# A change to a kernel

A Trainium2 kernel in raw Bass. Each change is traced through the code before it is run; then its result is given, and at the end why.

## The inputs

The reference program's inputs, by name, type and shape:

~~~text
L0_attn_x: float32 [32, 256, 128]
L0_attn_wq: float32 [128, 1024]
L0_attn_wk_down: float32 [128, 64]
L0_attn_wv_down: float32 [128, 64]
L0_attn_wk_up: float32 [32, 128]
L0_attn_wv_up: float32 [32, 128]
L0_attn_wo: float32 [1024, 128]
L0_ffn_switch_w: float32 [128, 8]
L0_ffn_switch_b: float32 [8]
L0_ffn_w1: float32 [8, 128, 512]
L0_ffn_b1: float32 [8, 512]
L0_ffn_w2: float32 [8, 512, 128]
L0_ffn_b2: float32 [8, 128]
L1_attn_w_qkv: float32 [384, 128]
L1_attn_w_out: float32 [128, 128]
L1_attn_b_out: float32 [128]
L1_ffn_w_gate: int32 [384, 128]
L1_ffn_w_up: int32 [384, 128]
L1_ffn_w_down: int32 [128, 384]
L2_attn_ln_gamma: float32 [128]
L2_attn_ln_beta: float32 [128]
L2_attn_W_in: float32 [128, 512]
L2_attn_b_in: float32 [512]
L2_attn_conv_w: float32 [256, 3]
L2_attn_conv_b: float32 [256]
L2_attn_W_delta: float32 [256, 256]
L2_attn_b_delta: float32 [256]
L2_attn_W_out: float32 [256, 128]
L2_attn_b_out: float32 [128]
L2_ffn_W1: float32 [8, 512, 128]
L2_ffn_b1: float32 [8, 512]
L2_ffn_W2: float32 [8, 128, 512]
L2_ffn_b2: float32 [8, 128]
L3_attn_w_in: float32 [256, 128]
L3_attn_b_in: float32 [256]
L3_attn_w_a: float32 [128, 1, 32]
L3_attn_b_a: float32 [128]
L3_attn_w_b: float32 [128, 1, 32]
L3_attn_b_b: float32 [128]
L3_attn_w_out: float32 [128, 256]
L3_attn_b_out: float32 [128]
L3_ffn_wqkv: float32 [2, 128, 1536]
L3_ffn_q_scale: float32 [2, 64]
L3_ffn_k_scale: float32 [2, 64]
L3_ffn_wo: float32 [2, 512, 128]
L3_ffn_ln_g: float32 [2, 128]
L3_ffn_ln_b: float32 [2, 128]
L3_ffn_w1: float32 [2, 128, 682]
L3_ffn_b1: float32 [2, 682]
L3_ffn_w2: float32 [2, 341, 128]
L3_ffn_b2: float32 [2, 128]
~~~

## The kernel

This version passes the check below. Parts that the changes do not touch are left out, as marked.

~~~python
import itertools
from contextlib import ExitStack
from dataclasses import dataclass
import numpy as np
import concourse.bass as bass
from concourse import mybir
F32 = mybir.dt.float32
I32 = mybir.dt.int32
U32 = mybir.dt.uint32
BF16 = mybir.dt.bfloat16
ALU = mybir.AluOpType
ACT = mybir.ActivationFunctionType
AX = mybir.AxisListType
P = 128
B, T = 32, 256
N = B * T
C = 512
ROUNDS = N // (2 * C)
# ... lines 19 to 21 left out
PRIME = 64
HEADS, N_KV, LAT = 8, 2, 32
EXPERTS, FF0 = 8, 512
FT0 = FF0 // P
TOK = N // P
# ... lines 27 to 32 left out
BLK = 32
class Step:
    def __init__(self, sem, by):
        self.sem, self.by, self.base, self.per = sem, by, by * PRIME, 0
        self.inc = (sem, by)
    def at(self, i, n=0):
        first = self.base + (n + 1) * self.by
        return (self.sem, i * (self.per * self.by) + first)
# ... lines 41 to 46 left out
            STEPS[name].base += (name in self.early) * per * STEPS[name].by
    def __exit__(self, *_):
        for name, per in self.per.items():
            STEPS[name].base += self.rounds * per * STEPS[name].by
            STEPS[name].per = 0
STEPS = {}
NUMBER = []
COMPUTE = [
    "mean", "centered", "squared", "variance", "deviation", "logged", "scaled", "normed", "copied",
    "projected", "freed_act", "freed_dve", "scores", "masked", "rowmax", "exps", "turned", "turned_sb",
    "mixed", "rowsum", "widened", "attended", "table", "sumsq", "rnorm", "straight", "crossed", "rotated", "unit",
    "up", "act_a", "act_b", "gated", "down", "silu", "weighed", "added", "prep", "prep_sb",
    "m1", "m2", "m3", "m4", "v1", "v2", "v3", "v4", "v5", "v6", "v7", "v8", "v9", "a1", "a2", "a3",
    "a4", "g1", "g2", "g3", "g4", "g5", "t_add", "first",
    "spread", "spread_sb", "q_ps", "q_sb", "k_ps", "k_sb", "v_ps", "v_sb", "o_ps", "o_sb",
    "v_mixed", "rawmax", "qt_ps", "qt_sb", "kt_ps", "kt_sb", "ot_ps", "ot_sb",
    "value_ps", "high_ps", "padded", "tapped", "convolved", "value", "gate_ps", "gate", "delta_ps", "tanh", "delta", "b_scan", "swept", "both", "fused", "gelu",
    "kv_ps", "k_exp", "k_relu", "q_exp", "q_relu", "k_phi", "q_phi", "heads_ps", "k_sum", "k_heads", "kv_heads", "num_ps",
    "den_ps", "den", "z_inv",
# ... lines 66 to 69 left out
def cols(i, u, width, parts=2):
    return bass.ds(i * (parts * width) + u * width, width)
def build(nc, a, out):
    ctx = ExitStack()
    with ctx:
# ... lines 75 to 78 left out
        for n in COMPUTE:
            STEPS[n] = Step(ctx.enter_context(nc.semaphore(n)), 1)
        for n in MOVES:
            STEPS[n] = Step(ctx.enter_context(nc.semaphore(n)), 16)
        for n in X_MOVES:
            STEPS[n] = Step(ctx.enter_context(nc.semaphore(n)), 16)
            STEPS[n].base = 0
        for n in POOL_MOVES:
            STEPS[n] = Step(ctx.enter_context(nc.semaphore(n)), 16)
            STEPS[n].base = 0
        m = {
# ... lines 90 to 92 left out
            "ident": keep("ident", [P, P]),
# ... lines 94 to 99 left out
        ps = ctx.enter_context(nc.psum_tensor("banks", [P, 8, C], F32))
# ... lines 101 to 123 left out
def on_chip(nc, mem):
    NUMBER.append(len(NUMBER))
    return lambda name, *shape, dt=F32: mem.enter_context(nc.sbuf_tensor(f"{name}_{NUMBER[-1]}", list(shape), dt))
def carve(area, *shapes):
    views, at = [], 0
# ... lines 129 to 136 left out
    S = STEPS
# ... lines 138 to 140 left out
def bank(ps, n, *shape):
    size = int(np.prod(shape))
    v = ps[:, n, 0:size]
    if len(shape) == 1:
        return v
    names = "abc"[:len(shape)]
    return v.rearrange(f"p ({' '.join(names)}) -> p {' '.join(names)}", **dict(zip(names[1:], shape[1:])))
def start(nc, m, a):
    S = STEPS
    with nc.Block() as block:
# ... lines 151 to 158 left out
        def _(pool):
            pool.memset(m["ident"][:], 0.0).then_inc(S["g1"].sem, 1)
# ... lines 161 to 169 left out
            for qb in range(2):
                pool.affine_select(out=m["causal"][:, qb, :], in_=m["causal"][:, qb, :], compare_op=ALU.is_ge,
                                   fill=NEG, base=qb * P, pattern=[[-1, T]], channel_multiplier=1)
                last = pool.affine_select(out=m["band"][:, qb, :], in_=m["band"][:, qb, :], compare_op=ALU.is_ge,
# ... lines 174 to 182 left out
def layer_norm(nc, ps, m, src, dst, ahead=(), clear=()):
    S, W = STEPS, 4
    R = N // (W * C)
    with ExitStack() as mem:
        buf = on_chip(nc, mem)
# ... lines 188 to 241 left out
def norm_pair(nc, ps, m, src, dst, dst2, gb):
    S, R, W = STEPS, 2 * ROUNDS, 4
    with ExitStack() as mem:
        buf = on_chip(nc, mem)
        rows, rows2 = buf("ln_rows", P, 3, W, P), buf("ln_rows2", P, 3, W, P)
        st, mv = buf("ln_stats", P, 2, 2, W, 6), buf("ln_moments", P, 2, R, W, 2)
        rs, shift = buf("ln_scale", P, 2, R, W), buf("ln_shift", P, R, W)
# ... lines 249 to 252 left out
        with Stage(1, mean=R, squared=R, variance=R, logged=R, deviation=R, centered=R, scaled=R, copied=R, normed=R // 2,
# ... lines 254 to 281 left out
            def _(dve):
                for n in range(R + 4):
                    if n < R:
                        dve.wait_ge(*S["mean"].at(0, n))
                        for t in range(W):
                            last = dve.bn_stats(st[:, 0, n % 2, t], ps[:, n % 3, t * P:(t + 1) * P])
                        last.then_inc(*S["squared"].inc)
                        dve.wait_ge(*S["squared"].at(0, n))
                        for t in range(W):
                            last = dve.bn_aggr(mv[:, 0, n, t], st[:, 0, n % 2, t])
# ... lines 292 to 297 left out
                    if 0 <= n - 2 < R:
                        c = n - 2
                        dve.wait_ge(*S["scaled"].at(0, c))
                        for t in range(W):
                            last = dve.bn_stats(st[:, 1, c % 2, t], rows[:, c % 3, t])
                        last.then_inc(*S["m3"].inc)
                        dve.wait_ge(*S["m3"].at(0, c))
                        for t in range(W):
                            last = dve.bn_aggr(mv[:, 1, c, t], st[:, 1, c % 2, t])
# ... lines 307 to 312 left out
            def _(act):
                act.preload_act_table_set("natural_log_exp_and_others")
                for n in range(R + 6):
# ... lines 316 to 320 left out
                    if 0 <= n - 1 < R:
# ... lines 322 to 326 left out
                        for t in range(W):
                            last = act.activation(rows[:, c % 3, t], ps[:, c % 3, t * P:(t + 1) * P], ACT.Identity,
# ... lines 329 to 346 left out
            def _(pool):
                for c in range(R):
# ... lines 349 to 351 left out
                    for t in range(W):
                        last = pool.tensor_scalar(rows2[:, c % 3, t], rows[:, c % 3, t], mv[:, 1, c, t, 0:1],
# ... lines 354 to 358 left out
def shift_in(pool, dst, src, i, u, width, free, parts=2, first=None):
    S = STEPS
    seqs = width // T
    pool.wait_ge(*free)
    pool.wait_ge(S["first"].sem, PRIME)
    for b in range(seqs):
        at = (i * (parts * width) + u * width if first is None else first) + b * T
        pool.tensor_copy(dst[0:64, b, :], src[0:64, bass.ds(at, T)])
        last = pool.tensor_copy(dst[64:128, b, 1:T], src[64:128, bass.ds(at, T - 1)])
# ... lines 368 to 372 left out
def written_out(rounds, lead, tail, body):
    for i in range(-lead, rounds + tail):
        body(i)
def there(i, n, per, rounds):
    return not isinstance(i, int) or 0 <= i * per + n < rounds * per
def first_layer(nc, ps, m, a):
    with ExitStack() as mem:
        buf = on_chip(nc, mem)
# ... lines 381 to 386 left out
        with ExitStack() as early:
            up_w, bias2 = on_chip(nc, early)("w1b1", P, EXPERTS, FF0 + FT0), on_chip(nc, early)("b2", P, EXPERTS, P)
            late = m["s"][:, N // 2:].rearrange("p (e f) -> p e f", e=EXPERTS)
            with ExitStack() as rows_mem:
                rows = on_chip(nc, rows_mem)("token_rows", P, TOK, P)
# ... lines 392 to 409 left out
def first_norm(nc, ps, m, a, r, w, rows, sorted_x):
    S, R = STEPS, ROUNDS * 2
    with ExitStack() as mem:
        buf = on_chip(nc, mem)
        xc, sq, sd = buf("ln_xc", P, 4, C), buf("ln_sq", P, 4, C), buf("ln_sd", P, 2, C)
        both, sb, zeros = buf("ident_switch", P, P + EXPERTS), buf("switch_b", P, EXPERTS), buf("zero_rows", P, 8, P)
# ... lines 416 to 426 left out
        with Stage(R, mean=1, centered=1, squared=1, variance=1, logged=1, deviation=1, normed=1, turned=1, turned_sb=1,
# ... lines 428 to 430 left out
                pool.tensor_copy(both[:, 0:P], m["ident"][:])
# ... lines 432 to 444 left out
            def _(pe):
                pe.wait_ge(S["g5"].sem, S["g5"].base + 1)
                for c in range(R + 4):
# ... lines 448 to 459 left out
                    if c >= 4:
                        pe.wait_ge(*S["normed"].at(c, -4))
                        pe.wait_ge(*S["v1"].at(c, -6))
                        for k in range(4):
                            b, at = tile_bank(c, k)
                            first = (c - 4) * C + k * P
                            mm = pe.matmul(ps[:, b, at:at + P + EXPERTS], m["xn"][:, first:first + P], both[:],
                                           start=True, stop=True)
                        mm.then_inc(*S["turned"].inc)
            @block.scalar
            def _(act):
                act.preload_act_table_set("natural_log_exp_and_others")
                for c in range(R + 2):
# ... lines 473 to 476 left out
                    if c >= 2:
# ... lines 478 to 482 left out
                        act.activation(sd[:, c % 2], sd[:, c % 2], ACT.Exp, scale=-0.5).then_inc(*S["deviation"].inc)
            @block.vector
            def _(dve):
                for c in range(R + 5):
# ... lines 487 to 491 left out
                    if 5 <= c:
# ... lines 493 to 495 left out
                        dve.wait_ge(*S["turned"].at(n, 0))
                        if n == 0:
                            dve.wait_ge(*early_in)
                        dve.tensor_copy(rows[:, 4 * n:4 * n + 4].rearrange("p (b k) d -> p b k d", b=2), got[:, :, :, 0:P])\
                            .then_inc(*S["turned_sb"].inc)
                        dve.tensor_tensor(r["lg"][:, 4 * n:4 * n + 4].rearrange("p (b k) e -> p b k e", b=2), got[:, :, :, P:],
                                          sb[:].unsqueeze(1).unsqueeze(1).to_broadcast([P, 2, 2, EXPERTS]), ALU.add)\
# ... lines 503 to 509 left out
        with Stage(1, prep=1, prep_sb=1), nc.Block() as block:
# ... lines 511 to 519 left out
            def _(dve):
                low, high, causal = slice(0, 64), slice(64, P), m["causal"]
                dve.tensor_scalar(w["hide"][low, 0], causal[low, 0, 0:P], -1e30, None, ALU.max)
                dve.tensor_scalar(w["hide"][low, 1], causal[low, 1, 64:64 + P], -1e30, None, ALU.max)
                dve.tensor_scalar(w["hide"][high, 0], causal[high, 0, 64:64 + P], -1e30, None, ALU.max)
                dve.tensor_scalar(w["hide"][high, 1], causal[high, 0, 0:P], -1e30, None, ALU.max)
                dve.tensor_copy(w["one"][:], m["ident"][:])
                for c in range(2):
                    dve.tensor_copy(w["wk"][:, c], wkd[:, c * LAT:(c + 1) * LAT].unsqueeze(1).to_broadcast([P, 4, LAT]))
                dve.wait_ge(*S["prep"].at(0, 0))
                dve.tensor_scalar(w["wq"][:].rearrange("p c l -> p (c l)"), ps[:, 0, 0:2 * P], float(P) ** -0.5, None,
                                  ALU.mult)
                dve.tensor_copy(w["wv"][:], bank(ps, 1, 2, P)).then_inc(*S["prep_sb"].inc)
def latent_attention(nc, ps, m, w, first_pair, pairs, move, weights):
    S = STEPS
    W = 3 * P
    with ExitStack() as mem:
        buf = on_chip(nc, mem)
# ... lines 538 to 590 stand in the diff
                                      wide[:, qb, c * P:(c + 1) * P], m["ident"][:])
            mm.then_inc(*S["spread"].inc)
        def pe_project(pe, i, n, w, name):
            for c in range(2):
                mm = pe.matmul(ps[:, 7, c * T:(c + 1) * T], w(c), xf[:, n % 2], start=True, stop=True)
            mm.then_inc(*S[name].inc)
        def pe_out(pe, i, n):
            pe.wait_ge(*S["attended"].at(i, n))
            for c in range(2):
                mm = pe.matmul(ps[:, 7, 0:T], wv[:, c], ot[:, c], start=(c == 0), stop=(c == 1))
            mm.then_inc(*S["o_ps"].inc)
        def pe_v(pe, i, n):
            for tb in range(2):
# ... lines 604 to 642 stand in the diff
                for i in range(-1, pairs + 1):
                    for u in range(2):
                        if here(i, u - 1, 2):
                            pool.wait_ge(*S["rowsum"].at(i, u - 1))
                            pool.wait_ge(*S["spread"].at(i, u - 2))
                            pool.tensor_copy(wide[:].rearrange("p q (h l) -> p (q h) l", l=LAT),
                                             rs[:].rearrange("p q h -> p (q h)").unsqueeze(2)
                                             .to_broadcast([P, 2 * HEADS, LAT])).then_inc(*S["widened"].inc)
                        if here(i, u + 2, 2):
                            at = (i * 2 + 2 * first_pair + u + 2) * T
                            pool.wait_ge(*S["v_ps"].at(i, u))
                            pool.tensor_copy(xf[:, u], m["xn"][:, at:at + T]).then_inc(*S["copied"].inc)
                        if here(i, u, 2):
                            for t in itertools.islice(tiles, TOK // (2 * pairs) - 1):
                                move(pool, t)
                            if here(i, u + 1, 2):
                                pool.wait_ge(*S["q_sb"].at(i, u + 1))
                            move(pool, next(tiles))
                pool.wait_ge(*S["moved0"].at(0, TOK - 1))
            @block.sync
            def _(sp):
                for dst, src in weights:
                    sp.dma_start(dst, src).then_inc(S["loaded"].sem, 16)
                sp.wait_ge(S["loaded"].sem, S["loaded"].base + 16 * len(weights))
# ... lines 667 to 744 stand in the diff
def route(nc, ps, r):
    S = STEPS
    E = EXPERTS
    with ExitStack() as mem:
        buf = on_chip(nc, mem)
        ints = buf("iotas_i", P, E + TOK + TILES + 8, dt=I32)
        nums = buf("iotas", P, E + TOK + TILES + 8)
        rank, starts, tile_no = nums[:, 0:E], nums[:, E:E + TOK], nums[:, E + TOK:]
        before, ones = buf("before", P, P), buf("ones", P, E * TOK)
        mx, oh, ex, big = buf("top", P, TOK), buf("chosen", P, TOK, E), buf("ex", P, TOK, E), buf("first_top", P, TOK)
        cnt, cum, pos = buf("count", P, E, TOK), buf("cum_count", P, E, TOK), buf("pos", P, E, TOK)
        ends, tiles, rows, adj = buf("row_ends", P, E + 1), buf("tile_ends", P, E + 1), buf("rows", P, E), buf("adj", P, E)
# ... lines 757 to 760 left out
        with Stage(1, v1=25, a1=1, m1=1), nc.Block() as block:
# ... lines 762 to 782 left out
            def _(act):
                act.wait_ge(*S["v1"].at(0, 1))
                act.activation(ex[:], lg[:], ACT.Exp).then_inc(*S["a1"].inc)
            @block.vector
            def _(dve):
                dve.wait_ge(S["g5"].sem, S["g5"].base + 2)
                done = S["v1"].inc
                dve.tensor_reduce(mx[:], lg[:], AX.X, ALU.max).then_inc(*done)
# ... lines 791 to 797 left out
                dve.tensor_reduce(big[:], oh[:], AX.X, ALU.max).then_inc(*done)
# ... lines 799 to 802 left out
                dve.tensor_reduce(mx[:], ex[:], AX.X, ALU.add).then_inc(*done)
                dve.wait_ge(*S["v1"].at(0, 5))
                dve.reciprocal(r["prob"][:], mx[:]).then_inc(*done)
                dve.wait_ge(*S["m1"].at(0, 0))
                dve.tensor_copy(cnt[:], bank(ps, 3, TOK, E).rearrange("p k e -> p e k")).then_inc(*done)
# ... lines 808 to 814 left out
                dve.tensor_tensor(rows[:], ends[:, 1:], ends[:, 0:E], ALU.subtract).then_inc(*done)
# ... lines 816 to 848 left out
    S = STEPS
    G, LAG = TILES // 4, 2
    with ExitStack() as mem:
        buf = on_chip(nc, mem)
        xs, xt, ys = buf("rows_in", P, 3, 4, P), buf("rows_turned", P, 2, C), buf("rows_out", P, 2, 4, P)
        w1, w2, hs = buf("w1b1_now", P, 2, FF0 + FT0), buf("w2b2_now", P, 4, FF0 + P), buf("hidden", P, 4, FT0, P)
        with Stage(1, turned=G, copied=G, up=TILES, gated=TILES, act_a=TILES, down=TILES, added=TILES, g1=TILES, g2=TILES,
                   fetched0=G // 3, fetched1=G // 3, fetched2=G // 3, stored0=G // 2, stored1=G // 2), nc.Block() as block:
# ... lines 857 to 928 left out
                    dve.tensor_copy(xt[:, g % 2], ps[:, 0]).then_inc(*S["copied"].inc)
# ... lines 930 to 946 left out
def gate_tokens(nc, ps, m, r, got):
    S, R = STEPS, ROUNDS * 2
    with ExitStack() as mem:
        gate = on_chip(nc, mem)("gate", P, 2, C)
        with Stage(R, silu=1, turned=1, weighed=1, added=1), nc.Block() as block:
            @block.scalar
            def _(act):
                act.preload_act_table_set("silu_and_others")
                for c in range(R):
                    for k in range(4):
                        t = 4 * c + k
                        last = act.activation(got[:, t], got[:, t], ACT.Silu, scale=r["prob"][:, t:t + 1])
# ... lines 959 to 982 left out
def linear_attention(nc, ps, m, weights, ahead):
    S, R = STEPS, 2 * ROUNDS
    KV_AT, Q_AT, HEADS_AT, DEN_AT, OUT_AT = 0, 2, 3, 5, 6
    with ExitStack() as mem:
        buf = on_chip(nc, mem)
        wq, wout, bout = weights
        blocks = buf("blocks", P, P)
# ... lines 990 to 1151 left out
    S, R = STEPS, 2 * ROUNDS
# ... lines 1153 to 1155 left out
        buf = on_chip(nc, mem)
# ... lines 1157 to 1238 left out
def scan_mixer(nc, ps, m, weights):
    S, R = STEPS, 2 * ROUNDS
    IT = INNER // P
    E = T + 1
    with ExitStack() as mem:
        buf = on_chip(nc, mem)
# ... lines 1245 to 1413 left out
    S = STEPS
# ... lines 1415 to 1417 left out
        buf = on_chip(nc, mem)
# ... lines 1419 to 1435 left out
                            sp.wait_ge(S["first"].sem, PRIME)
# ... lines 1437 to 1480 left out
HEAD = 10
def conv_weights(nc, mem, m, area, a):
    buf = on_chip(nc, mem)
    head = carve(area, (HEAD, 2, P))[0]
# ... lines 1485 to 1487 left out
    pairs = [(win, a["L3_attn_w_in"].rearrange("p (q e) -> p q e", q=2)),
             (wout, a["L3_attn_w_out"].rearrange("(q p) h -> p q h", p=P)),
             (bi[:], a["L3_attn_b_in"]), (bo[:], column(a["L3_attn_b_out"]))]
    W = 3 * BLK
# ... lines 1492 to 1504 left out
def conv_mixer(nc, ps, m, weights, ahead):
    S = STEPS
    SEQS, K = 16, T // BLK
    R = B // SEQS
    ZS, OUTS = SEQS, SEQS // 2
    CS = C // (SEQS * K)
    SETS = BLK // CS
    with ExitStack() as mem:
        buf = on_chip(nc, mem)
        head, rest, bi, bt, bo, win, wout = weights
# ... lines 1515 to 1567 left out
                        act.wait_ge(S["first"].sem, PRIME)
# ... lines 1569 to 1615 left out
def local_attention(nc, ps, m, weights, ahead, ffn_weights, after, out):
    S = STEPS
    QW = HEADS * DH
    R = TOK // 4
    with ExitStack() as mem:
        buf = on_chip(nc, mem)
        wqkv, wo, rope, qks = weights
        tab = buf("rope_scaled", P, 2, 4, DH)
        hide, one = buf("hide", P, 2, 2, P, dt=BF16), buf("ident_bf", P, P, dt=BF16)
# ... lines 1625 to 1627 left out
        qt, kt = buf("qt", P, 2, 4, P), buf("kt", P, 2, 4, T)
        va, vm = buf("v_tok", P, 4, QW), buf("v_mixed", P, QW)
        pr, pt = buf("probs", P, 2, HEADS, P), buf("probs_t", P, 2, C)
        nr, nm = buf("minus_raw", P, HEADS), buf("minus_max", P, 2, HEADS)
        sums, rs = buf("row_sums", P, 2, HEADS), buf("inv_sums", P, HEADS)
        o, ot = buf("attended_tok", P, QW), buf("ot", P, 4, P)
# ... lines 1634 to 1643 left out
        def here(i, n, per=4):
            return there(i, n, per, R)
# ... lines 1646 to 1660 left out
        def pe_scores(pe, i, k):
            tb, b0 = k % 2, 2 * (k % 2)
            pe.wait_ge(*S["qt_sb"].at(i, k))
            pe.wait_ge(*S["kt_sb"].at(i, k))
            pe.wait_ge(*S["exps"].at(i, 2 * (k - 2) + 1))
            for par in range(2):
                rows = slice(64 * par, 64 * par + 64)
                for w in range(2):
                    pe.matmul(bank(ps, b0 + par, 4, P)[64 * w:64 * w + 64], one[rows, rows],
                              hide[rows, tb, w:w + 1].to_broadcast([64, 4, P]), start=True, stop=False)
            keys = kt[:, k // 2].rearrange("p c (w t) -> p c w t", t=WINDOW)
            for c in range(4):
                for par in range(2):
                    rows = slice(64 * par, 64 * par + 64)
                    for w in range(2):
                        if tb == 0:
                            near = keys[rows, c, 0:2]
                        else:
                            near = keys[rows, c, 2:4] if w else keys[rows, c, 2:0:-1]
                        mm = pe.matmul(ps[64 * w:64 * w + 64, b0 + par, c * P:(c + 1) * P],
                                       qt[rows, k % 2, c, 64 * w:64 * w + 64], near, start=False, stop=(c == 3))
            mm.then_inc(*S["scores"].inc)
        def pe_turn(pe, i, k, h):
            pe.wait_ge(*S["exps"].at(i, 2 * k + h))
            pe.wait_ge(*S["turned_sb"].at(i, 2 * k + h - 1))
            for n in range(4):
                mm = pe.transpose(ps[:, 4, n * P:(n + 1) * P], pr[:, k % 2, 4 * h + n], m["ident"][:])
            mm.then_inc(*S["turned"].inc)
        def pe_mix(pe, i, k, h):
            tb = k % 2
            pe.wait_ge(*S["turned_sb"].at(i, 2 * k + h))
            if h == 0:
                pe.wait_ge(*S["attended"].at(i, k - 1))
                pe.wait_ge(*S["v_sb"].at(i, k))
                if tb:
                    pe.wait_ge(*S["v_mixed"].at(i, k // 2))
            for n in range(4):
                at = slice((4 * h + n) * DH, (4 * h + n + 1) * DH)
                for w in range(2):
                    mm = pe.matmul(ps[64 * w:64 * w + 64, 5, at], pt[:, h, n * P + 64 * w:n * P + 64 * w + 64],
                                   vm[:, at] if tb and not w else va[:, k % 4, at], start=True, stop=True)
            mm.then_inc(*S["mixed"].inc)
        def pe_project(pe, i, k, n, j, name):
            pe_free(pe, i, k, j)
            w = "qkv".index(name) * QW
            pe.wait_ge(*S["copied"].at(i, n // 2))
            pe.matmul(ps[:, misc(k, j)], hf[:, n // 2 % 2, 0, n % 2 * P:(n % 2 + 1) * P], wqkv[:, w:w + QW],
                      start=True, stop=True).then_inc(*S[name + "_ps"].inc)
# ... lines 1709 to 1719 left out
        per.update(copied=2, v_mixed=2, exps=8, turned=8, turned_sb=8, mixed=8)
# ... lines 1721 to 1749 left out
                def slot(i, k):
                    if here(i, k + 1):
                        heads = by_head(st[:, (k + 1) % 4, QW:])
                        pool.wait_ge(*S["rnorm"].at(i, k + 1))
                        pool.wait_ge(*S["rotated"].at(i, k + 1))
                        pool.tensor_tensor(heads, heads, rn[:, (k + 1) % 4, 8:].unsqueeze(2).to_broadcast([P, HEADS, DH]),
                                           ALU.mult).then_inc(*S["unit"].inc)
                    if here(i, k + 2):
                        pool.wait_ge(*S["q_sb"].at(i, k + 2))
                        pool.wait_ge(*S["k_sb"].at(i, k + 2))
                        pool.wait_ge(*S["rotated"].at(i, k))
                        cross(i, k, 0)
                        if here(i, k):
                            pool.wait_ge(*S["rowmax"].at(i, k))
                        cross(i, k, 1).then_inc(*S["crossed"].inc)
                    if k % 2 and here(i, k):
                        pool.wait_ge(*S["v_sb"].at(i, k))
                        pool.wait_ge(*S["mixed"].at(i, 2 * (k - 2) + 1))
                        if here(i, k + 1):
                            pool.wait_ge(*S["unit"].at(i, k + 1))
                        if here(i, k + 2):
                            pool.wait_ge(*S["crossed"].at(i, k + 2))
                        pool.tensor_copy(vm[0:64], va[0:64, k % 4])
                        pool.tensor_copy(vm[64:128], va[64:128, k % 4 - 1]).then_inc(*S["v_mixed"].inc)
                        pool.wait_ge(*S["v_mixed"].at(i, k // 2))
                    if k % 2 == 0 and here(i, k + 4):
                        first = (i * 2 + k // 2 + 2) * T
                        pool.wait_ge(*S["unit"].at(i, k + 1))
                        pool.wait_ge(*S["crossed"].at(i, k + 2))
                        shift_in(pool, hf[:, k // 2], m["xn"], i, 0, T, S["v_ps"].at(i, k + 1), first=first)
                        pool.wait_ge(*S["copied"].at(i, k // 2 + 2))
# ... lines 1781 to 1784 left out
                def slot(i, k):
                    if here(i, k):
                        pe_scores(pe, i, k)
                    if here(i, k + 1):
                        pe_turn_qk(pe, i, k, QT_AT, "qt")
                    if here(i, k - 3):
                        pe_free(pe, i, k, OUT_AT)
                        pe.wait_ge(*S["ot_sb"].at(i, k - 3))
                        for c in range(4):
                            mm = pe.matmul(ps[:, misc(k, OUT_AT), 0:P], wo[:, c], ot[:, c], start=(c == 0), stop=(c == 3))
                        mm.then_inc(*S["o_ps"].inc)
                    if here(i, k + 3):
                        pe_project(pe, i, k, k + 3, Q_AT, "q")
                    if here(i, k - 1):
                        pe_turn(pe, i, k - 1, 0)
                    if here(i, k + 1):
                        pe_turn_qk(pe, i, k, KT_AT, "kt")
                    if here(i, k + 3):
                        pe_project(pe, i, k, k + 3, K_AT, "k")
                    if here(i, k - 1):
                        pe_turn(pe, i, k - 1, 1)
                    if here(i, k + 1):
                        pe_project(pe, i, k, k + 1, V_AT, "v")
                    if here(i, k - 2):
                        pe_free(pe, i, k, OT_AT)
                        pe.wait_ge(*S["attended"].at(i, k - 2))
                        for c in range(4):
                            mm = pe.transpose(ps[:, misc(k, OT_AT), c * P:(c + 1) * P], o[:, c * P:(c + 1) * P],
                                              m["ident"][:])
                        mm.then_inc(*S["ot_ps"].inc)
                    if here(i, k - 1):
                        pe_mix(pe, i, k - 1, 0)
                        pe_mix(pe, i, k - 1, 1)
# ... lines 1818 to 1821 left out
                def exps(i, k, heads):
                    for head in heads:
                        c, par = divmod(head, 2)
                        last = act.activation(pr[:, k % 2, head], ps[:, 2 * (k % 2) + par, c * P:(c + 1) * P], ACT.Exp,
                                              scale=rn[:, k % 4, head:head + 1], bias=nm[:, k % 2, 4 * par + c:4 * par + c + 1],
                                              accum_out=sums[:, k % 2, head:head + 1])
                    return last
# ... lines 1829 to 1858 left out
                        exps(i, k, range(2, 4)).then_inc(*S["exps"].inc)
# ... lines 1860 to 1876 left out
                        exps(i, k, range(4, 8)).then_inc(*S["exps"].inc)
# ... lines 1878 to 1891 left out
                dve.tensor_copy(one[:], m["ident"][:]).then_inc(S["g5"].sem, 1)
                dve.wait_ge(S["g5"].sem, S["g5"].base + 3)
                def turned(i, k, h):
                    dve.wait_ge(*S["turned"].at(i, 2 * k + h))
                    dve.wait_ge(*S["mixed"].at(i, 2 * (k - 1) + h))
                    dve.tensor_copy(pt[:, h], ps[:, 4]).then_inc(*S["turned_sb"].inc)
# ... lines 1898 to 1922 left out
                        dve.wait_ge(S["first"].sem, PRIME)
# ... lines 1924 to 1954 left out
    buf = on_chip(nc, mem)
# ... lines 1956 to 1969 left out
def gelu_ffn(nc, ps, m, mem, weights, ready, LR, out, hs_home, h_home, rows_home, wide_home):
    S, R = STEPS, 2 * ROUNDS
    FT = 3
    OUT_AT, ROWS_AT, BACK_AT = 7, 0, 1
    GATE_AT, UP_AT = (3, 5), (4, 6)
    buf = on_chip(nc, mem)
    w1, w2, b1, b2, gb = weights
    hs, h, rows = carve(hs_home, (3, 2, T))[0], carve(h_home, (4, C))[0], carve(rows_home, (2, 4, P))[0]
    gg, hd, gate = carve(wide_home, (3, C), (3, C), (2, C))
    st, mv = buf("ln_stats", P, 2, 4, 6), buf("ln_moments", P, R, 4, 2)
    rs, shift = buf("ln_scale", P, R, 4), buf("ln_shift", P, R, 4)
# ... lines 1981 to 1997 left out
        pool.memset(hs[:], 0.0).then_inc(S["first"].sem, 1)
        pool.wait_ge(S["first"].sem, S["first"].base + 1)
# ... lines 2000 to 2186 left out
~~~

## The check

Each version is built for the chip and then run in the instruction-level simulator with its race detector on. The run must end, and the outputs must be finite and agree with the reference within bounds. A version can fail by a data race, a semaphore race, a deadlock, NaN or inf, wrong values, a read of memory that it has not written, or a refusal by the build. The simulator fills memory that was never written with NaN and refuses most reads of bytes that still belong to an earlier tile.

## Change 1, to the kernel above

~~~diff
--- before.py
+++ after.py
@@ -538,53 +538,55 @@
         wq, wk, wv, wvd, hide, one = (w[n] for n in ("wq", "wk", "wv", "wvd", "hide", "one"))
         xf = buf("xf", P, 2, T)
         qt, kt, v = buf("qt", P, 2, 2, T), buf("kt", P, 2, 2, T), buf("v_tok", P, 2, 2, N_KV * LAT)
-        pr, nm, pt = buf("probs", P, 2, 2, W), buf("minus_max", P, 2, 2, 2), buf("probs_t", P, 4, 2, W)
+        pr, nm, pt = buf("probs", P, 2, 4, W), buf("minus_max", P, 2, 2, 2, 2), buf("probs_t", P, 2, 4, W)
         sums, rs = buf("row_sums", P, 2, 2, HEADS), buf("inv_sums", P, 2, HEADS)
         wide = buf("inv_wide", P, 2, HEADS * LAT)
         rt, ot = buf("inv_spread", P, 2 * T), buf("ot", P, 2, T)
         def here(i, n, per):
             return there(i, n, per, pairs)
-        def pe_scores(pe, i, j):
-            u, c, s = j % 8 // 4, j % 4 // 2, j % 2
-            pe.wait_ge(*S["exps"].at(i, j - 2))
-            if j % 4 == 0:
-                pe.wait_ge(*S["k_sb"].at(i, j // 4))
-                pe.wait_ge(*S["q_sb"].at(i, j // 4))
-            b0 = 2 * s
-            for e in range(2):
-                rows = slice(32 * (2 * s + e), 32 * (2 * s + e) + 32)
-                pe.matmul(ps[:, b0 + e, P:W], qt[rows, u, c, P:T], kt[rows, u, c, :], start=True, stop=False)
-            for e in range(2):
-                rows = slice(32 * (2 * s + e), 32 * (2 * s + e) + 32)
-                pe.matmul(ps[:, b0 + e, 0:P], qt[rows, u, c, 0:P], kt[rows, u, c, 0:P], start=False, stop=False)
-            for e in range(2):
-                rows = slice(64 * e, 64 * e + 64)
-                for h in range(2):
-                    mm = pe.matmul(bank(ps, b0 + e, 3, P)[64 * h:64 * h + 64, ::2], one[rows, rows],
-                                   hide[rows, h:h + 1].to_broadcast([64, 2, P]), start=False, stop=True)
-            mm.then_inc(*S["scores"].inc)
-        def pe_turn(pe, i, j):
-            pe.wait_ge(*S["exps"].at(i, j))
-            pe.wait_ge(*S["turned_sb"].at(i, j - 1))
-            for e in range(2):
-                for k in range(3):
-                    mm = pe.transpose(ps[:, 4 + e, k * P:(k + 1) * P], pr[:, j % 2, e, k * P:(k + 1) * P], m["ident"][:])
+        def blocks(x, g, t):
+            return x[:, g % 2].rearrange("p h w -> p (h w)")[:, 4 * t * P:4 * (t + 1) * P]
+        def pe_scores(pe, i, g):
+            u, c = g % 4 // 2, g % 2
+            pe.wait_ge(*S["exps"].at(i, g - 1))
+            if c == 0:
+                pe.wait_ge(*S["k_sb"].at(i, g // 2))
+                pe.wait_ge(*S["q_sb"].at(i, g // 2))
+            for r in range(4):
+                rows = slice(32 * r, 32 * r + 32)
+                pe.matmul(ps[:, r, P:W], qt[rows, u, c, P:T], kt[rows, u, c, :], start=True, stop=False)
+            for r in range(4):
+                rows = slice(32 * r, 32 * r + 32)
+                pe.matmul(ps[:, r, 0:P], qt[rows, u, c, 0:P], kt[rows, u, c, 0:P], start=False, stop=False)
+            for s in range(2):
+                for e in range(2):
+                    rows = slice(64 * e, 64 * e + 64)
+                    for h in range(2):
+                        mm = pe.matmul(bank(ps, 2 * s + e, 3, P)[64 * h:64 * h + 64, ::2], one[rows, rows],
+                                       hide[rows, h:h + 1].to_broadcast([64, 2, P]), start=False, stop=True)
+                mm.then_inc(*S["scores"].inc)
+        def pe_turn(pe, i, g, t):
+            pe.wait_ge(*S["turned_sb"].at(i, 3 * g + t - 2))
+            for k in range(4):
+                mm = pe.transpose(ps[:, 4 + (g + t) % 2, k * P:(k + 1) * P], blocks(pr, g, t)[:, k * P:(k + 1) * P],
+                                  m["ident"][:])
             mm.then_inc(*S["turned"].inc)
         def pe_mix(pe, i, g):
             u, c = g % 4 // 2, g % 2
-            pe.wait_ge(*S["turned_sb"].at(i, 2 * g + 1))
-            pe.wait_ge(*S["v_sb"].at(i, g // 2))
+            pe.wait_ge(*S["turned_sb"].at(i, 3 * g + 2))
             if c == 0:
+                pe.wait_ge(*S["v_sb"].at(i, g // 2))
                 pe.wait_ge(*S["attended"].at(i, g // 2 - 1))
             for kb in range(2):
                 for r in range(4):
                     mm = pe.matmul(ps[32 * r:32 * r + 32, 6, c * T + kb * P:(c + 1) * T], v[:, u, kb, c * LAT:(c + 1) * LAT],
-                                   pt[:, (2 * g + r // 2) % 4, r % 2, kb * T:T + kb * P], start=(kb == 0), stop=(kb == 1))
+                                   pt[:, g % 2, r, kb * T:T + kb * P], start=(kb == 0), stop=(kb == 1))
             mm.then_inc(*S["mixed"].inc)
         def pe_spread(pe, i, n):
             pe.wait_ge(*S["widened"].at(i, n))
-            if here(i, n + 2, 2):
-                pe.wait_ge(*S["k_sb"].at(i, n + 2))
+            pe.wait_ge(*S["o_sb"].at(i, n - 1))
+            if here(i, n + 1, 2):
+                pe.wait_ge(*S["v_sb"].at(i, n + 1))
             for c in range(2):
                 for qb in range(2):
                     mm = pe.transpose(ps[:, 7, (2 * c + qb) * P:(2 * c + qb + 1) * P],
@@ -604,39 +606,39 @@
                 mm = pe.matmul(ps[:, 7, T + tb * 64:T + (tb + 1) * 64], xf[:, n % 2, tb * P:(tb + 1) * P], wvd[:],
                                start=True, stop=True)
             mm.then_inc(*S["v_ps"].inc)
-        names = dict(copied=2, scores=8, rowmax=8, exps=8, turned=8, turned_sb=8, mixed=4, rowsum=2, widened=2, spread=2,
+        names = dict(copied=2, scores=8, rowmax=16, exps=4, turned=12, turned_sb=12, mixed=4, rowsum=2, widened=2, spread=2,
                      spread_sb=2, attended=2, q_ps=2, q_sb=2, k_ps=2, k_sb=2, v_ps=2, v_sb=2, o_ps=2, o_sb=2)
         with Stage(pairs, **names), Stage(1, moved0=TOK), nc.Block() as block:
             @block.tensor
             def _(pe):
-                def body(i):
-                    for t in range(8):
-                        u, at = t // 4, t % 4
-                        if here(i, t + 1, 8):
-                            pe_scores(pe, i, t + 1)
-                        if here(i, t - 1, 8):
-                            pe_turn(pe, i, t - 1)
-                        if t % 2 and here(i, (t - 3) // 2, 4):
-                            pe_mix(pe, i, (t - 3) // 2)
-                        if at == 0 and here(i, u - 1, 2):
-                            pe_spread(pe, i, u - 1)
-                        if at == 1 and here(i, u + 1, 2):
-                            pe.wait_ge(*S["k_sb"].at(i, u + 1))
-                            pe.wait_ge(*S["spread_sb"].at(i, u - 1))
-                            pe_project(pe, i, u + 1, lambda c: wq[:, c], "q_ps")
-                        if at == 2:
-                            if here(i, u + 1, 2):
-                                pe.wait_ge(*S["q_sb"].at(i, u + 1))
-                            if here(i, u - 1, 2):
-                                pe_out(pe, i, u - 1)
-                            if here(i, u + 1, 2):
-                                pe_v(pe, i, u + 1)
-                        if at == 3 and here(i, u + 2, 2):
-                            pe.wait_ge(*S["o_sb"].at(i, u - 1))
-                            pe.wait_ge(*S["v_sb"].at(i, u + 1))
-                            pe.wait_ge(*S["copied"].at(i, u + 2))
-                            pe_project(pe, i, u + 2, lambda c: wk[:, c].rearrange("p r l -> p (r l)"), "k_ps")
-                written_out(pairs, 1, 1, body)
+                def slot(i, g):
+                    u = g // 2
+                    if here(i, g - 2, 4):
+                        pe_mix(pe, i, g - 2)
+                    if here(i, g, 4):
+                        pe_scores(pe, i, g)
+                    if here(i, g - 1, 4):
+                        pe_turn(pe, i, g - 1, 0)
+                        pe_turn(pe, i, g - 1, 1)
+                    if g % 2 == 0 and here(i, u - 1, 2):
+                        pe_spread(pe, i, u - 1)
+                    if g % 2 == 1 and here(i, u + 1, 2):
+                        pe.wait_ge(*S["k_sb"].at(i, u + 1))
+                        pe_project(pe, i, u + 1, lambda c: wq[:, c], "q_ps")
+                    if here(i, g - 1, 4):
+                        pe_turn(pe, i, g - 1, 2)
+                    if g % 2 == 0 and here(i, u + 1, 2):
+                        pe.wait_ge(*S["copied"].at(i, u + 1))
+                        pe.wait_ge(*S["spread_sb"].at(i, u - 1))
+                        pe_project(pe, i, u + 1, lambda c: wk[:, c].rearrange("p r l -> p (r l)"), "k_ps")
+                    if g % 2 == 1:
+                        if here(i, u + 1, 2):
+                            pe.wait_ge(*S["q_sb"].at(i, u + 1))
+                        if here(i, u - 1, 2):
+                            pe_out(pe, i, u - 1)
+                        if here(i, u + 1, 2):
+                            pe_v(pe, i, u + 1)
+                written_out(pairs, 1, 1, lambda i: [slot(i, g) for g in range(4)])
             @block.gpsimd
             def _(pool):
                 tiles = iter(range(TOK))
@@ -667,78 +669,85 @@
             @block.scalar
             def _(act):
                 act.preload_act_table_set("exp_and_others")
-                def exps(i, j):
-                    u, c, s = j % 8 // 4, j % 4 // 2, j % 2
-                    act.wait_ge(*S["rowmax"].at(i, j))
-                    act.wait_ge(*S["turned"].at(i, j - 2))
-                    if j % 4 == 0:
-                        act.wait_ge(*S["rowsum"].at(i, j // 4 - 2))
-                    for e in range(2):
-                        head = 4 * c + 2 * s + e
+                def exps(i, g):
+                    u, c = g % 4 // 2, g % 2
+                    act.wait_ge(*S["turned"].at(i, 3 * (g - 2) + 2))
+                    if c == 0:
+                        act.wait_ge(*S["rowsum"].at(i, g // 2 - 2))
+                    for s in range(2):
                         for qb in range(2):
                             span = slice(qb * P, P + qb * T)
-                            last = act.activation(pr[:, j % 2, e, span], ps[:, 2 * s + e, span], ACT.Exp,
-                                                  bias=nm[:, s, qb, e:e + 1], accum_out=sums[:, u, qb, head:head + 1])
+                            act.wait_ge(*S["rowmax"].at(i, 4 * g + 2 * s + qb))
+                            for e in range(2):
+                                head = 4 * c + 2 * s + e
+                                last = act.activation(pr[:, g % 2, 2 * s + e, span], ps[:, 2 * s + e, span], ACT.Exp,
+                                                      bias=nm[:, g % 2, s, qb, e:e + 1],
+                                                      accum_out=sums[:, u, qb, head:head + 1])
                     last.then_inc(*S["exps"].inc)
-                def body(i):
-                    for t in range(8):
-                        u, at = t // 4, t % 4
-                        if here(i, t, 8):
-                            exps(i, t)
-                        if at == 0 and here(i, u - 1, 2):
-                            act.wait_ge(*S["spread"].at(i, u - 1))
-                            act.wait_ge(*S["attended"].at(i, u - 2))
-                            act.activation(rt[:], ps[:, 7], ACT.Copy).then_inc(*S["spread_sb"].inc)
-                        if at == 1 and here(i, u + 1, 2):
-                            act.wait_ge(*S["q_ps"].at(i, u + 1))
-                            act.wait_ge(*S["scores"].at(i, 4 * u - 1))
-                            act.activation(qt[:, 1 - u], bank(ps, 7, 2, T), ACT.Copy).then_inc(*S["q_sb"].inc)
-                        if at == 2:
-                            if here(i, u - 1, 2):
-                                act.wait_ge(*S["o_ps"].at(i, u - 1))
-                            if here(i, u + 1, 2):
-                                act.wait_ge(*S["v_ps"].at(i, u + 1))
-                                act.wait_ge(*S["mixed"].at(i, 2 * u - 1))
-                                act.activation(v[:, 1 - u], ps[:, 7, T:T + P].rearrange("p (t l) -> p t l", t=2),
-                                               ACT.Copy).then_inc(*S["v_sb"].inc)
-                            if here(i, u - 1, 2):
-                                act.wait_ge(S["first"].sem, PRIME)
-                                act.activation(m["s"][:, bass.ds((i * 2 + 2 * first_pair + u - 1) * T, T)], ps[:, 7, 0:T], ACT.Copy)\
-                                    .then_inc(*S["o_sb"].inc)
-                written_out(pairs, 1, 1, body)
+                def slot(i, g):
+                    u = g // 2
+                    if g % 2 == 0 and here(i, u, 2):
+                        act.wait_ge(*S["v_ps"].at(i, u))
+                        act.wait_ge(*S["mixed"].at(i, 2 * (u - 2) + 1))
+                        act.activation(v[:, u % 2], ps[:, 7, T:T + P].rearrange("p (t l) -> p t l", t=2),
+                                       ACT.Copy).then_inc(*S["v_sb"].inc)
+                    if g % 2 == 0 and here(i, u - 2, 2):
+                        act.wait_ge(*S["o_ps"].at(i, u - 2))
+                        act.wait_ge(S["first"].sem, PRIME)
+                        act.activation(m["s"][:, bass.ds((i * 2 + 2 * first_pair + u - 2) * T, T)], ps[:, 7, 0:T], ACT.Copy)\
+                            .then_inc(*S["o_sb"].inc)
+                    if g % 2 == 1 and here(i, u + 1, 2):
+                        act.wait_ge(*S["k_ps"].at(i, u + 1))
+                        act.activation(kt[:, 1 - u], bank(ps, 7, 2, T), ACT.Copy).then_inc(*S["k_sb"].inc)
+                    if here(i, g, 4):
+                        exps(i, g)
+                written_out(pairs, 1, 1, lambda i: [slot(i, g) for g in range(4)])
+                slot(pairs + 1, 0)
             @block.vector
             def _(dve):
-                def rowmax(i, j):
-                    s = j % 2
-                    dve.wait_ge(*S["scores"].at(i, j))
-                    dve.wait_ge(*S["exps"].at(i, j - 2))
-                    dve.tensor_reduce(nm[:, s, 0], ps[:, 2 * s:2 * s + 2, 0:P], AX.X, ALU.max, negate=True)
-                    dve.tensor_reduce(nm[:, s, 1], ps[:, 2 * s:2 * s + 2, P:W], AX.X, ALU.max, negate=True)\
-                        .then_inc(*S["rowmax"].inc)
-                def body(i):
-                    for t in range(8):
-                        u, at = t // 4, t % 4
-                        if at == 0 and here(i, u - 1, 2):
-                            dve.wait_ge(*S["exps"].at(i, t - 1))
-                            dve.wait_ge(*S["widened"].at(i, u - 2))
-                            dve.reciprocal(rs[:], sums[:, 1 - u]).then_inc(*S["rowsum"].inc)
-                        if at == 2 and here(i, u - 1, 2):
-                            dve.wait_ge(*S["mixed"].at(i, 2 * u - 1))
-                            dve.wait_ge(*S["spread_sb"].at(i, u - 1))
-                            dve.wait_ge(*S["o_ps"].at(i, u - 2))
-                            dve.tensor_tensor(ot[:], bank(ps, 6, 2, T), rt[:].rearrange("p (c t) -> p c t", c=2), ALU.mult)\
-                                .then_inc(*S["attended"].inc)
-                        if here(i, t + 1, 8):
-                            rowmax(i, t + 1)
-                        if here(i, t - 1, 8):
-                            dve.wait_ge(*S["turned"].at(i, t - 1))
-                            dve.wait_ge(*S["mixed"].at(i, (t - 5) // 2))
-                            dve.tensor_copy(pt[:, (t - 1) % 4], ps[:, 4:6, 0:W]).then_inc(*S["turned_sb"].inc)
-                        if at == 3 and here(i, u + 2, 2):
-                            dve.wait_ge(*S["k_ps"].at(i, u + 2))
-                            dve.wait_ge(*S["scores"].at(i, t))
-                            dve.tensor_copy(kt[:, u], bank(ps, 7, 2, T)).then_inc(*S["k_sb"].inc)
-                written_out(pairs, 1, 1, body)
+                def rowmax(i, g, s, qb):
+                    if qb == 0:
+                        dve.wait_ge(*S["scores"].at(i, 2 * g + s))
+                        dve.wait_ge(*S["exps"].at(i, g - 2))
+                    dve.tensor_reduce(nm[:, g % 2, s, qb], ps[:, 2 * s:2 * s + 2, qb * P:P + qb * T], AX.X, ALU.max,
+                                      negate=True).then_inc(*S["rowmax"].inc)
+                def turned(i, g, t):
+                    dve.wait_ge(*S["turned"].at(i, 3 * g + t))
+                    if t == 0:
+                        dve.wait_ge(*S["mixed"].at(i, g - 2))
+                    dve.tensor_copy(blocks(pt, g, t), ps[:, 4 + (g + t) % 2]).then_inc(*S["turned_sb"].inc)
+                def slot(i, g):
+                    u = g // 2
+                    if g % 2 == 0 and here(i, u - 1, 2):
+                        dve.wait_ge(*S["exps"].at(i, g - 1))
+                        dve.wait_ge(*S["widened"].at(i, u - 2))
+                        dve.reciprocal(rs[:], sums[:, 1 - u]).then_inc(*S["rowsum"].inc)
+                    if g % 2 == 1 and here(i, u - 1, 2):
+                        dve.wait_ge(*S["mixed"].at(i, 2 * u - 1))
+                        dve.wait_ge(*S["spread_sb"].at(i, u - 1))
+                        dve.wait_ge(*S["o_ps"].at(i, u - 2))
+                        dve.tensor_tensor(ot[:], bank(ps, 6, 2, T), rt[:].rearrange("p (c t) -> p c t", c=2), ALU.mult)\
+                            .then_inc(*S["attended"].inc)
+                    if here(i, g, 4):
+                        rowmax(i, g, 0, 0)
+                        rowmax(i, g, 0, 1)
+                    if here(i, g - 1, 4):
+                        turned(i, g - 1, 0)
+                    if here(i, g, 4):
+                        rowmax(i, g, 1, 0)
+                    if g % 2 == 0 and here(i, u - 1, 2):
+                        dve.wait_ge(*S["spread"].at(i, u - 1))
+                        dve.wait_ge(*S["attended"].at(i, u - 2))
+                        dve.tensor_copy(rt[:], ps[:, 7]).then_inc(*S["spread_sb"].inc)
+                    if g % 2 == 1 and here(i, u + 1, 2):
+                        dve.wait_ge(*S["q_ps"].at(i, u + 1))
+                        dve.tensor_copy(qt[:, 1 - u], bank(ps, 7, 2, T)).then_inc(*S["q_sb"].inc)
+                    if here(i, g, 4):
+                        rowmax(i, g, 1, 1)
+                    if here(i, g - 1, 4):
+                        turned(i, g - 1, 1)
+                        turned(i, g - 1, 2)
+                written_out(pairs, 1, 1, lambda i: [slot(i, g) for g in range(4)])
         S["loaded"].base += 16 * len(weights)
 def tile_rows(dram, first, count):
     return dram[:].rearrange("(t p) d -> p t d", p=P)[:, bass.ds(first, count), :]
~~~

### Trace

**1. Hunks.**
- Buffers: `pr` becomes `[P,2,4,W]`, `nm` gains a two-slot axis, and `pt` becomes `[P,2,4,W]`.
- `pe_scores` now works on a group g of four heads, banks 0–3, with two `scores` increments.
- `pe_turn` is three packed blocks of four transposes, into banks 4/5 alternately. Its `exps` wait is removed.
- `pe_mix` moves its `v_sb` wait under `c == 0`.
- `pe_spread` waits on `o_sb(n-1)` and `v_sb(n+1)` instead of `k_sb(n+2)`.
- Counts: `rowmax=16, exps=4, turned=12, turned_sb=12`.
- The PE body becomes `slot(i, g)`, and the k projection moves to even g with waits `copied(u+1)` and `spread_sb(u-1)`.
- ACT now makes `k_sb`, `v_sb`, `o_sb` and the exps. DVE makes `q_sb`, `spread_sb`, the row maxima and the `turned` copies.

**2. Shapes and counts.** `pr[:, g % 2]` flattened holds 4 × 384 = 1536 columns, and three blocks of 512 cover it exactly. `span` is 0:128 for qb=0 and 128:384 for qb=1, so every column is written. Four groups a pair give 8 `scores`, 16 `rowmax`, 4 `exps`, 12 `turned` and 12 `turned_sb`. All agree with `names`. `pr` grows by 6 KiB per partition, `pt` stays at 12 KiB, and the full SBUF total cannot be formed from the printed lines.

**3. Score banks.** In `pe_scores(g)`, banks 0–3 are overwritten after `exps(g-1)`. Since `exps(g-1)` follows the row maxima of g-1, both readers are finished. The first `scores` increment comes after banks 0 and 1 got their masks; the mask matmuls still running touch banks 2 and 3, while DVE reads `ps[:, 0:2]`. PE matmuls complete in program order (the Trainium skill, TensorE page), so one increment covers the earlier ones. Row tiles r=0..3 write different banks. Nothing collides here.

**4. Turn banks.** Turns of group g use banks 4+(g+t)%2: g=0 gives 4,5,4; g=1 gives 5,4,5. The wait `turned_sb.at(i, 3*g+t-2)` frees the bank used two turns earlier. For g=1, t=0, bank 5, index 1 is group 0's t=1 copy, the last user of bank 5. That access is ordered.

**5. What orders a turn after its probabilities?** `pe_turn` reads `blocks(pr, g, t)`, and the diff drops `pe.wait_ge(*S["exps"].at(i, j))`. In a middle slot, PE runs `pe_scores(pe, i, g)` first, whose line `pe.wait_ge(*S["exps"].at(i, g - 1))` covers the turns of g-1 that follow. This holds only where `here(i, g, 4)` is true.

**6. Last trip.** Take i=pairs, g=0. `here(pairs, 0, 4)` is 4·pairs < 4·pairs, false, so no `pe_scores` and no `exps` wait. `here(pairs, -1, 4)` is true, so `pe_turn(pe, i, -1, 0)` runs for group 4·pairs−1. Before it PE passes:
- `pe_mix` of group 4·pairs−2, waiting on `turned_sb` index 3·(4·pairs−2)+2 and, when c is 0, on `v_sb` and `attended(g//2 - 1)`;
- the turn's own `turned_sb` wait at 3·(4·pairs−1)−2, the second turn of group 4·pairs−2.

Does any of these imply `exps(4·pairs−1)`? The DVE copies of group 4·pairs−2 are issued in DVE slot 4·pairs−1 with that group's row maxima, and those need only `scores`. ACT's exponentials come after the row maxima, and PE waits on nothing from them. `attended` concerns earlier groups, and ACT makes that `v_sb` before the last group's exponentials. So the last group's transposes can read `pr[:, 1]` while ACT is still writing it. This is an unordered read and write of SBUF.

**7. Bank 7 in steady state.** Order on PE: even slot, spread(u-1), then k(u+1); odd slot, q(u+1), out(u-1), v(u+1). Spread waits for `o_sb(u-2)` and `v_sb(u)`; k waits for `spread_sb(u-1)`; q waits for `k_sb(u+1)`; out and v wait for `q_sb(u+1)`. In the middle every previous reader is waited for, but the guard for the v reader sits only inside `pe_spread`.

**8. Bank 7 on the first trip.** At i=−1, g=2 (u=1): k(0). At g=3: q(0), then `pe_v(0)` writes `ps[:, 7, 256:384]`. At i=0, g=0 (u=0), `here(0, -1, 2)` is false, so there is no `pe_spread` and no `v_sb(0)` wait. Then `here(0, 1, 2)` holds and the k projection for n=1 runs with
`pe.wait_ge(*S["copied"].at(i, u + 1))` and `pe.wait_ge(*S["spread_sb"].at(i, u - 1))`.
The second is at index −1, which is the base value, so it is already met. `copied(1)` comes from Pool at i=−1, u=1, after only `v_ps(-1)`, also already met. `pe_scores(0)` just before waits `exps(-1)` (met), `k_sb(0)` and `q_sb(0)`, all ahead of v.

ACT meanwhile runs `act.activation(v[:, u % 2], ps[:, 7, T:T + P]...)` for `v_sb(0)` after `v_ps(0)`. The c=1 k matmul writes `ps[:, 7, 256:512]`. No semaphore PE has passed is raised after ACT's read. The removed block had `pe.wait_ge(*S["v_sb"].at(i, u + 1))` before this projection; no replacement runs on this trip. The PSUM page says such a same-bank access by TensorE and ScalarE is a collision if it overlaps in time.

**9. Remaining places.** Scanning for a cycle in slot 2u: DVE's reciprocal waits `exps(2u-1)`; Pool widens; PE spreads needing `o_sb(u-2)` and `v_sb(u)`, both at the head of ACT's slot; DVE copies `rt` and PE projects k, which ACT copies in slot 2u+1. Each wait points to earlier work, so no cycle shows. `slot(pairs + 1, 0)` does nothing, since `here(pairs+1, -2, 2)` is 2·pairs < 2·pairs; the final `o_sb` is made in slot(pairs, 2). `kt` and `qt` are rewritten only after k or q matmuls that follow the last scores using the slot. `nm` has two slots guarded by `exps(g-2)`. These add no fault.

**10. Weighing.** These two orderings are absent: the k projection for n=1 over bank 7 against ACT's read of v(0), met earliest, and the last group's turns against its exponentials. The first is unordered on every schedule, even though the score matmuls between them may hide it in time. The second could also yield stale values, but later. The forecast is a data race, with wrong values as the weaker alternative should the detector miss it.

Verdict before the run: it fails with a data race (chance of passing: 4 in 100).

### Result

The version failed with a data race.

~~~text
PsumBankConflict: PSUM bank conflict (core 0): PE WRITE(banks) and the earlier Activation READ(banks) both use PSUM bank 7, partitions 0-31, and nothing orders them: the earlier instruction is Activation instruction #51 and engine PE is only synchronized with Activation instructions through #50.
Prior Instruction I-2881 : ACT Activation wait:S[mixed]>=62 out=[dt.float32@v_tok_6_set:[[256, 128], [1, 128]]] in=[dt.float32@banks_set+3840:[[4096, 128], [1, 128]], 0, 1, 0] func=ActivationFunctionType.Copy  update:S[v_sb]++1
Current Instruction I-892 :  PE Matmult wait:S[spread_sb]>=64 out=[dt.float32@banks_set+3584:[[4096, 128], [1, 256]]] in=[dt.float32@xf_6_set+256:[[512, 128], [1, 256]], dt.float32@wk_lat_0_set:[[256, 128], [1, 128]]] start_tensor_calc=True stop_tensor_calc=True tile_size=(128, 128) tile_position=(0, 0) 
~~~

## Trying a fix

Step 8 found it: PE's bank 7 write, waiting `spread_sb`>=64, is k(1); Activation #51 reads v(0). The `v_sb` wait returns there. Step 6's missing `exps` wait is restored, and `exps` waits for both `rowmax` reads of its banks, since step 3 overlooked concurrent DVE and ACT reads.

~~~diff
--- before.py
+++ after.py
@@ -567,4 +567,5 @@
                 mm.then_inc(*S["scores"].inc)
         def pe_turn(pe, i, g, t):
+            pe.wait_ge(*S["exps"].at(i, g))
             pe.wait_ge(*S["turned_sb"].at(i, 3 * g + t - 2))
             for k in range(4):
@@ -630,4 +631,5 @@
                     if g % 2 == 0 and here(i, u + 1, 2):
                         pe.wait_ge(*S["copied"].at(i, u + 1))
+                        pe.wait_ge(*S["v_sb"].at(i, u))
                         pe.wait_ge(*S["spread_sb"].at(i, u - 1))
                         pe_project(pe, i, u + 1, lambda c: wk[:, c].rearrange("p r l -> p (r l)"), "k_ps")
@@ -678,5 +680,5 @@
                         for qb in range(2):
                             span = slice(qb * P, P + qb * T)
-                            act.wait_ge(*S["rowmax"].at(i, 4 * g + 2 * s + qb))
+                            act.wait_ge(*S["rowmax"].at(i, 4 * g + 2 * s + 1))
                             for e in range(2):
                                 head = 4 * c + 2 * s + e
~~~

PE now passes ACT's read of v before every k projection, and the last turns follow their exponentials. ACT touches a pair of score banks only after DVE's second maximum. Counts and buffers stay the same. The added waits point to earlier work: `v_sb` heads ACT's slot, and `rowmax` never waits on the same group's exponentials. No cycle shows; the remaining risk is another ordering that the first message hid. Chance of passing: 86 in 100.

The patched version passed the check.

The run confirms that the patched version ends without a reported race; it was not run on a chip. The `v_sb` wait cures the reported fault. No run tested the other two hunks alone, so no run shows that either is needed; the case for them rests on reading the code. In the middle slots the new PE waits repeat order already there. The `rowmax` hunk rules out the overlap of ACT's `qb=0` exponentials with DVE's second maximum, two reads of the same banks and quadrants that the bank rule forbids at the same time. The printed lines show no further place to mend.

## Why change 1 failed

The deciding rule is the PSUM page's in the Trainium skill: TensorE and ScalarE may not touch one bank and quadrant together, even in different columns. Before the change, `pe.wait_ge(*S["v_sb"].at(i, u + 1))` guarded this projection.

On a chip an overlap raises `PSUM_COLLISION` and can spoil v; whether the two would overlap there is not run.

The trace in hindsight. Step 8 decided it: it named the pair, the trip and the wait already met at the base value. One remark in step 6 is false: the row maxima do not need only `scores`, since `rowmax` also waits on `exps(g - 2)`. That wait concerns an earlier group, so the step's conclusion stands. Step 3's "Nothing collides here" left out ACT's `qb=0` reads beside DVE's second maximum in the same banks; no run reported that pair.

Step 6's fault is real in the code but was not the one reported. It touches turns 0 and 1 of the last group; turn 2 follows `pe_spread`, whose `widened` wait comes after `exps`. The patched version closes it with an `exps` wait in every `pe_turn`.

To carry over. When a change moves a PSUM bank's guarding wait into a helper that runs only on some trips, evaluate each remaining wait on the first trip, where an index of −1 is already met, and on the last trip, and look for another engine's read or write in the same bank and quadrant, whatever its columns.
